# A change to a kernel

A Trainium2 kernel in Tile for eight cores. Each change is traced through the code before it is run; then its result is given, and at the end why.

## The inputs

From the reference program:

~~~python
kernel_name = 'mk_seq_preln_d1_jaxref_r2_0fa339'
~~~

The reference program's inputs, by name, type and shape, before any split over the cores:

~~~text
L0_attn_x: bfloat16 [2, 4096, 512]
L0_attn_ln_gamma: bfloat16 [512]
L0_attn_ln_beta: bfloat16 [512]
L0_attn_W_in: bfloat16 [2048, 512]
L0_attn_conv_w: bfloat16 [1024, 1, 4]
L0_attn_conv_b: bfloat16 [1024]
L0_attn_A_log: bfloat16 [1024, 16]
L0_attn_D_param: bfloat16 [1024]
L0_attn_W_xproj: bfloat16 [33, 1024]
L0_attn_W_dt: bfloat16 [1024, 33]
L0_attn_b_dt: bfloat16 [1024]
L0_attn_W_out: bfloat16 [512, 1024]
L0_ffn_cond: bfloat16 [4, 2048, 256]
L0_ffn_mask: bfloat16 [4, 2048]
L0_ffn_W_shared: bfloat16 [512, 512]
L0_ffn_W_expert: bfloat16 [512, 512]
L0_ffn_W_gate: bfloat16 [512, 7]
L0_ffn_bias: bfloat16 [512]
~~~

## The kernel

This version passes the check below.

~~~python
from concourse import mybir
import concourse.bass as bass
DT = mybir.dt
ALU = mybir.AluOpType
ACTF = mybir.ActivationFunctionType
AX = mybir.AxisListType
BF = DT.bfloat16
FP = DT.float32
T = 512
NCH = 8
NS = 16
EPS = 1e-5
CH4 = ("core_b", "hbm")
def input_shard_spec():
    return {
        "L0_attn_conv_w": (CH4, None, None),
        "L0_attn_conv_b": (CH4,),
        "L0_attn_A_log": (CH4, None),
        "L0_attn_D_param": (CH4,),
        "L0_attn_W_dt": (CH4, None),
        "L0_attn_b_dt": (CH4,),
        "L0_attn_W_xproj": (None, CH4),
        "L0_attn_W_out": (None, CH4),
    }
def kernel(tc, ins, outs):
    nc = tc.nc
    V, S, G, PE = nc.vector, nc.scalar, nc.gpsimd, nc.tensor
    x_in = ins["L0_attn_x"]
    out = outs[0]
    pid = nc.partition_id()
    b = pid // 4
    q = pid % 4
    xgd = [nc.dram_tensor(f"xgd{c}", [8, 128, 512], BF) for c in range(NCH)]
    cd = [nc.dram_tensor(f"cd{c}", [NS, T], BF) for c in range(NCH)]
    og = [nc.dram_tensor(f"og{c}", [8, 128, 512], BF) for c in range(NCH)]
    import contextlib
    with contextlib.ExitStack() as es:
        cp = es.enter_context(tc.tile_pool(name="const", bufs=1))
        pers = es.enter_context(tc.tile_pool(name="pers", bufs=1))
        wk = es.enter_context(tc.tile_pool(name="wk", bufs=2))
        sm = es.enter_context(tc.tile_pool(name="sm", bufs=4))
        ap_ = es.enter_context(tc.tile_pool(name="ap", bufs=10))
        gp = es.enter_context(tc.tile_pool(name="gp", bufs=3))
        psw = es.enter_context(tc.psum_pool(name="psw", bufs=3))
        psy = es.enter_context(tc.psum_pool(name="psy", bufs=2))
        psm = es.enter_context(tc.psum_pool(name="psm", bufs=3))
        rvd = [nc.dram_tensor(f"rvd{c}", [128, 8, 256], BF) for c in range(NCH - 1)]
        rlast = pers.tile([128, 8, 256], BF, name="rlast")
        recv = rvd + [rlast]
        xpd = [nc.dram_tensor(f"xpd{c}", [8, 32, T], BF) for c in range(NCH)]
        xpe = [nc.dram_tensor(f"xpe{c}", [8, 1, T], BF) for c in range(NCH)]
        es.enter_context(tc.manual_schedule(engines={mybir.EngineType.PE, mybir.EngineType.Activation,
                                                     mybir.EngineType.DVE, mybir.EngineType.Pool}))
        x0 = [wk.tile([128, 512], BF, name="x0", tag="xt", bufs=4) for j in range(4)]
        win = wk.tile([128, 4, 512], BF, name="win", tag="wnat", bufs=1)
        W_in = ins["L0_attn_W_in"]
        for j in range(4):
            (nc.sync, nc.scalar)[j % 2].dma_start(out=x0[j][:], in_=x_in[bass.ds(b, 1), j * 128:(j + 1) * 128, :].rearrange("o p f -> (o p) f"))
        nc.scalar.dma_start(out=win[:, 0:2, :], in_=W_in[bass.ds(q * 256, 256), :].rearrange("(m p) k -> p m k", p=128))
        nc.sync.dma_start(out=win[:, 2:4, :], in_=W_in[bass.ds(q * 256 + 1024, 256), :].rearrange("(m p) k -> p m k", p=128))
        def load(shape, src, name, eng=None, dt=BF):
            t = cp.tile(shape, dt, name=name)
            (eng or nc.sync).dma_start(out=t[:], in_=src)
            return t
        al = load([128, 2, NS], ins["L0_attn_A_log"][:].rearrange("(m p) n -> p m n", p=128), "al", nc.scalar)
        xown = [None] * 3
        for c in (1, 2):
            xown[c] = cp.tile([128, 512], BF, name=f"xown{c}")
        nc.sync.dma_start(out=xown[1][:], in_=x_in[bass.ds(b, 1), bass.ds(q * 128 + T, 128), :].rearrange("o p f -> (o p) f"))
        gam = load([128, 4], ins["L0_attn_ln_gamma"][:].rearrange("(k p) -> p k", p=128), "gam")
        bet = load([128, 4], ins["L0_attn_ln_beta"][:].rearrange("(k p) -> p k", p=128), "bet")
        cw = load([128, 2, 4], ins["L0_attn_conv_w"][:].rearrange("(m p) o k -> p m (o k)", p=128), "cw")
        cb = load([128, 2], ins["L0_attn_conv_b"][:].rearrange("(m p) -> p m", p=128), "cb")
        wxp = cp.tile([33, 256], BF, name="wxp")
        nc.sync.dma_start(out=wxp[0:32, :], in_=ins["L0_attn_W_xproj"][1:33, :])
        nc.sync.dma_start(out=wxp[32:33, :], in_=ins["L0_attn_W_xproj"][0:1, :])
        wdt = load([128, 2, 33], ins["L0_attn_W_dt"][:].rearrange("(m p) k -> p m k", p=128), "wdt")
        bdt = load([128, 2], ins["L0_attn_b_dt"][:].rearrange("(m p) -> p m", p=128), "bdt")
        dp = load([128, 2], ins["L0_attn_D_param"][:].rearrange("(m p) -> p m", p=128), "dp")
        nc.sync.dma_start(out=xown[2][:], in_=x_in[bass.ds(b, 1), bass.ds(q * 128 + 2 * T, 128), :].rearrange("o p f -> (o p) f"))
        wout = load([128, 4, 256], ins["L0_attn_W_out"][:].rearrange("(j p) d -> p j d", p=128), "wout")
        wg = load([128, 4, 7], ins["L0_ffn_W_gate"][:].rearrange("(k p) e -> p k e", p=128), "wg")
        fb = load([1, 512], ins["L0_ffn_bias"][:].rearrange("(o f) -> o f", o=1), "fb")
        idf = cp.tile([128, 128], FP, name="idf")
        ident = cp.tile([128, 128], BF, name="ident")
        G.memset(idf[:], 1.0)
        G.affine_select(out=idf[:], in_=idf[:], pattern=[[-1, 128]], compare_op=ALU.is_equal,
                        fill=0.0, base=0, channel_multiplier=1)
        mhalf = cp.tile([128, 4], FP, name="mhalf")
        V.memset(mhalf[:], -0.5)
        lgs = cp.tile([128, 8], FP, name="lgs")
        V.memset(lgs[:], -3.0e38)
        mone = cp.tile([128, 1], FP, name="mone")
        V.memset(mone[:], -1.0)
        ones1 = cp.tile([1, 128], BF, name="ones1")
        V.memset(ones1[:], 1.0)
        dmat = cp.tile([128, 65], BF, name="dmat")
        V.memset(dmat[:], 0.0)
        V.tensor_copy(out=ident[:], in_=idf[:])
        for h in range(2):
            hs = slice(h * 64, h * 64 + 64)
            V.tensor_copy(out=dmat[hs, 1:65], in_=idf[hs, hs])
            V.tensor_sub(out=dmat[hs, 0:64], in0=dmat[hs, 0:64], in1=ident[hs, hs])
        hm = cp.tile([128, 2], FP, name="hm")
        V.tensor_reduce(out=hm[:], in_=idf[:].rearrange("p (h r) -> p h r", h=2), axis=AX.X, op=ALU.add)
        drep = cp.tile([128, 65, NS], BF, name="drep")
        def ln_tiles(xts, res):
            n = len(xts)
            mv = sm.tile([128, 4, 2], FP, name="mv")
            for i, xt in enumerate(xts):
                bst = sm.tile([128, 6], FP, name="bst")
                V.bn_stats(out=bst[:], in_=xt[:])
                V.bn_aggr(out=mv[:, i, :], in_=bst[:])
            vv = sm.tile([128, 4], FP, name="vv")
            V.tensor_scalar(out=vv[:, 0:n], in0=mv[:, 0:n, 1], scalar1=1.0 + EPS, scalar2=EPS * EPS,
                            op0=ALU.mult, op1=ALU.add)
            rs = sm.tile([128, 4], FP, name="rs")
            G.tensor_tensor(out=rs[:, 0:n], in0=vv[:, 0:n], in1=mhalf[:, 0:n], op=ALU.pow)
            yield
            for i, xt in enumerate(xts):
                xn = wk.tile([128, 512], BF, name="xn")
                V.tensor_scalar(out=xn[:], in0=xt[:], scalar1=mv[:, i, 0:1], scalar2=rs[:, i:i + 1],
                                op0=ALU.subtract, op1=ALU.mult)
                tp = psm.tile([128, 4, 128], BF, name="tp", tag="mm")
                for k in range(4):
                    PE.transpose(out=tp[:, k, :], in_=xn[:, k * 128:(k + 1) * 128], identity=ident[:])
                S.copy(res[i], tp[:].rearrange("p a b -> p (a b)"))
                yield
        def f32(src, shape, name):
            t = cp.tile(shape, FP, name=name)
            V.tensor_copy(out=t[:], in_=src)
            return t
        A = cp.tile([128, 2, NS], FP, name="A")
        iA = cp.tile([128, 2, NS], FP, name="iA")
        iAb = cp.tile([128, 2, NS], BF, name="iAb")
        iAr = cp.tile([128, 2, NS], FP, name="iAr")
        wt = cp.tile([128, 4, 4, 128], BF, name="wt")
        biasx = cp.tile([128, 4], FP, name="biasx")
        cdg = cp.tile([128, 2, 4, 128], BF, name="cdg")
        idg = cp.tile([128, 2, NS, 128], BF, name="idg")
        wxT = cp.tile([128, 2, 33], BF, name="wxT")
        sel = cp.tile([128, 32], BF, name="sel")
        selF = cp.tile([128, 32], FP, name="selF")
        wdBC = cp.tile([128, 2, 128], BF, name="wdBC")
        wd0 = cp.tile([4, 2, 128], BF, name="wd0")
        iAT = cp.tile([NS, 2, 128], BF, name="iAT")
        def prep_in():
            bps = psy.tile([128, 4], FP, name="bps", tag="yp0", bufs=1)
            for k in range(4):
                tp = psm.tile([128, 4, 128], BF, name="tp", tag="mm")
                for m in range(4):
                    PE.transpose(out=tp[:, m, :], in_=win[:, m, k * 128:(k + 1) * 128], identity=ident[:])
                wraw = wk.tile([128, 4, 128], BF, name="wraw", tag="ot", bufs=2)
                S.copy(wraw[:], tp[:])
                yield
                V.tensor_scalar(out=wt[:, k, :, :], in0=wraw[:], scalar1=gamf[:, k:k + 1], scalar2=None, op0=ALU.mult)
                for m in range(4):
                    PE.matmul(bps[:, m:m + 1], lhsT=wraw[:, m, :], rhs=bet[:, k:k + 1], start=(k == 0 and m == 0),
                              stop=(k == 3 and m == 3), skip_group_check=True)
            V.tensor_copy(out=biasx[:], in_=bps[:])
        def prep_conv():
            for m in range(2):
                for k in range(4):
                    V.tensor_scalar(out=cdg[:, m, k, :], in0=ident[:], scalar1=cwf[:, m, k:k + 1], scalar2=None, op0=ALU.mult)
            tp = psm.tile([128, 2, 34], BF, name="tpx", tag="mm")
            for m in range(2):
                PE.transpose(out=tp[:, m, 0:33], in_=wxp[:, m * 128:(m + 1) * 128], identity=ident[0:33, 0:33])
            V.tensor_copy(out=wxT[:], in_=tp[:, :, 0:33])
        def prep_A():
            S.activation(A[:], al[:], ACTF.Exp)
            V.tensor_scalar(out=A[:], in0=A[:], scalar1=-1.0, scalar2=None, op0=ALU.mult)
            V.tensor_scalar(out=iA[:], in0=A[:], scalar1=1e-8, scalar2=None, op0=ALU.add)
            V.reciprocal(out=iA[:], in_=iA[:])
            V.tensor_copy(out=iAb[:], in_=iA[:])
            V.tensor_copy(out=iAr[:], in_=iAb[:])
        def prep_x():
            V.tensor_reduce(out=selF[:], in_=idf[:].rearrange("p (r n) -> p n r", n=32), axis=AX.X, op=ALU.add)
            V.tensor_copy(out=sel[:], in_=selF[:])
            rp = wk.tile([128, 2, 132], BF, name="rep", bufs=1)
            for m in range(2):
                V.tensor_copy(out=rp[:, m, 0:128].rearrange("p (r n) -> p r n", r=4),
                              in_=wdt[:, m, 1:33].unsqueeze(1).to_broadcast([128, 4, 32]))
                V.tensor_copy(out=rp[:, m, 128:132], in_=wdt[:, m, 0:1].to_broadcast([128, 4]))
            for wid, src, dst in ((128, lambda m: rp[:, m, 0:128], wdBC), (4, lambda m: rp[:, m, 128:132], wd0),
                                  (NS, lambda m: iAb[:, m, :], iAT)):
                tp = psm.tile([wid, 2, 128], BF, name="tpw", tag="mm")
                for m in range(2):
                    PE.transpose(out=tp[:, m, :], in_=src(m), identity=ident[:])
                V.tensor_copy(out=dst[:], in_=tp[:])
        woT = cp.tile([128, 2, 512], BF, name="woT")
        wsT = cp.tile([128, 4, 512], BF, name="wsT")
        weT = cp.tile([128, 4, 512], BF, name="weT")
        carry = [cp.tile([128, NS], BF, name=f"carry{m}") for m in range(2)]
        def late_weights():
            for m in range(2):
                for n in range(NS):
                    V.tensor_scalar(out=idg[:, m, n, :], in0=ident[:], scalar1=iAr[:, m, n:n + 1], scalar2=None, op0=ALU.mult)
        def ffn_weights():
            yield 0
            for i, (nm, dst) in enumerate((("L0_ffn_W_shared", wsT), ("L0_ffn_W_expert", weT))):
                src = wk.tile([128, 4, 512], BF, name="wffn", tag="wnat", bufs=1)
                nc.sync.dma_start(out=src[:], in_=ins[nm][:].rearrange("(j p) k -> p j k", p=128))
                yield 3 + i * 5
                for k in range(4):
                    tp = psm.tile([128, 4, 128], BF, name="tp", tag="mm")
                    for j in range(4):
                        PE.transpose(out=tp[:, j, :], in_=src[:, j, k * 128:(k + 1) * 128], identity=ident[:])
                    yield 4 + i * 5 + k
                    S.copy(dst[:, k, :], tp[:].rearrange("p a b -> p (a b)"))
            for m in range(2):
                tp = psm.tile([128, 4, 128], BF, name="tp", tag="mm")
                for j in range(4):
                    PE.transpose(out=tp[:, j, :], in_=wout[:, j, m * 128:(m + 1) * 128], identity=ident[:])
                yield 13 + m
                S.copy(woT[:, m, :], tp[:].rearrange("p a b -> p (a b)"))
        cc = es.enter_context(tc.collective(
            replica_groups=[list(range(8))],
            shared_outs=[t[:] for t in recv + xgd[1:] + xpd + xpe + og], sems=4 * NCH))
        sems = cc.sems
        st = [dict() for _ in range(NCH)]
        hold = [False]
        def fe0(c):
            d = st[c]
            if c < 3:
                xt = xown[c]
            else:
                xt = wk.tile([128, 512], BF, name="xt", tag="xt", bufs=4)
                nc.sync.dma_start(out=xt[:], in_=x_in[bass.ds(b, 1), bass.ds(q * 128 + c * T, 128), :].rearrange("o p f -> (o p) f"))
            yield 4
            mv = sm.tile([128, 2], FP, name="mv1")
            bst = sm.tile([128, 6], FP, name="bst")
            V.bn_stats(out=bst[:], in_=xt[:])
            yield 5
            V.bn_aggr(out=mv[:], in_=bst[:])
            yield 6
            vv = sm.tile([128, 1], FP, name="vv1")
            V.tensor_scalar(out=vv[:], in0=mv[:, 1:2], scalar1=1.0 + EPS, scalar2=EPS * EPS, op0=ALU.mult, op1=ALU.add)
            rs = sm.tile([128, 1], FP, name="rs1")
            G.tensor_tensor(out=rs[:], in0=vv[:], in1=mhalf[:, 0:1], op=ALU.pow)
            yield 12
            xn = wk.tile([128, 512], BF, name="xn")
            V.tensor_scalar(out=xn[:], in0=xt[:], scalar1=mv[:, 0:1], scalar2=rs[:, 0:1], op0=ALU.subtract, op1=ALU.mult)
            yield 13
            tp = psm.tile([128, 4, 128], BF, name="tp", tag="mm")
            for k in range(4):
                PE.transpose(out=tp[:, k, :], in_=xn[:, k * 128:(k + 1) * 128], identity=ident[:])
            yield 14
            snd = wk.tile([128, 512], BF, name="xsnd", bufs=1)
            S.copy(snd[:], tp[:].rearrange("p a b -> p (a b)"))
            n = cc.remote_dma_broadcast_einops(xgd[c][:], snd[:], remote_sem=sems[4 * c], repeat="R p f -> S R p f")
            yield 19
            cc.wait_inc(sems[4 * c], n, acquire=[xgd[c][:]])
            xnT = wk.tile([128, 4, 4, 128], BF, name="xnT", bufs=2)
            nc.sync.dma_start(out=xnT[:].rearrange("p j k t -> p j (k t)"),
                              in_=xgd[c][bass.ds(b * 4, 4)].rearrange("j p f -> p j f"))
            d["xnT"] = xnT
        def in_proj_x(c, f=None):
            d = st[c]
            yield 2
            xnT = d["xnT"]
            xpre = wk.tile([128, 2, T + 3], BF, name="xpre", bufs=2)
            d["xpre"] = xpre
            if c == 0:
                V.memset(xpre[:, :, 0:3], 0.0)
            else:
                S.copy(xpre[:, :, 0:3], st[c - 1]["xpre"][:, :, T:T + 3])
            for m in range(2):
                ps = psm.tile([128, T], FP, name="ps_in", tag="mm")
                for k in range(4):
                    PE.matmul(ps[:], lhsT=wt[:, k, m, :], rhs=xnT[:, :, k, :], start=(k == 0), stop=(k == 3))
                    if k == 1:
                        yield 2 * m + 3
                yield 2 * m + 4
                if f is not None and m == 0:
                    next(f)
                S.activation(xpre[:, m, 3:T + 3], ps[:], ACTF.Identity, bias=biasx[:, m:m + 1])
        def pre_x(c, fn=ACTF.Identity):
            d = st[c]
            yield 6
            xs = wk.tile([128, 2, T], BF, name="xs", bufs=3)
            d["xs"] = xs
            for m in range(2):
                ps = psm.tile([128, T], FP, name="ps_cv", tag="mm")
                for k in range(4):
                    PE.matmul(ps[:], lhsT=cdg[:, m, k, :], rhs=d["xpre"][:, m, k:k + T], start=(k == 0), stop=(k == 3))
                    if k == 1:
                        yield 2 * m + 7
                yield 2 * m + 8
                S.activation(xs[:, m, :], ps[:], fn, bias=cbf[:, m:m + 1])
        def pre_z(c, fn=ACTF.Identity):
            d = st[c]
            yield 10
            zs = wk.tile([128, 2, T], BF, name="zs", bufs=4)
            d["zs"] = zs
            for m in range(2):
                ps = psm.tile([128, T], FP, name="ps_z", tag="mm")
                for k in range(4):
                    PE.matmul(ps[:], lhsT=wt[:, k, 2 + m, :], rhs=d["xnT"][:, :, k, :], start=(k == 0), stop=(k == 3))
                    if k == 1:
                        yield 2 * m + 11
                yield 2 * m + 12
                S.activation(zs[:, m, :], ps[:], fn, bias=biasx[:, 2 + m:3 + m])
        def pre_dt(c, fn=ACTF.Identity):
            d = st[c]
            yield 14
            dtt = wk.tile([128, 2, T], FP, name="dtt")
            d["dt"] = dtt
            g, gD = d["g"]
            for m in range(2):
                ps = psm.tile([128, T], FP, name="ps_dt", tag="mm")
                PE.matmul(ps[:], lhsT=wdBC[:, m, :], rhs=g[:], start=True, stop=False)
                PE.matmul(ps[:], lhsT=wd0[:, m, :], rhs=gD[:], start=False, stop=True)
                yield 15 + m
                S.activation(dtt[:, m, :], ps[:], fn, bias=bdtf[:, m:m + 1])
        def act_group(cx, cz, cd_):
            yield 19
            if cx is not None:
                xs = st[cx]["xs"]
                S.activation(xs[:], xs[:], ACTF.Silu)
            for z in cz:
                zs = st[z]["zs"]
                S.activation(zs[:], zs[:], ACTF.Silu)
            if cd_ is not None:
                dtt = st[cd_]["dt"]
                S.activation(dtt[:], dtt[:], ACTF.Softplus)
                yield 26
                V.tensor_scalar(out=dtt[:], in0=dtt[:], scalar1=0.001, scalar2=None, op0=ALU.add)
                st[cd_]["dtok"] = True
        def silu_x(c):
            yield 5
            xs = st[c]["xs"]
            S.activation(xs[:], xs[:], ACTF.Silu)
        def xproj(c):
            d = st[c]
            yield 23
            xs = d["xs"]
            ps = psm.tile([33, T], FP, name="ps_xp", tag="mm")
            for m in range(2):
                PE.matmul(ps[:], lhsT=wxT[:, m, :], rhs=xs[:, m, :], start=(m == 0), stop=(m == 1))
            yield 24
            xpb = wk.tile([33, T], BF, name="xpb", bufs=1)
            S.copy(xpb[:], ps[:])
            sem = sems[4 * c + 1]
            n = cc.remote_dma_broadcast_einops(xpd[c][:], xpb[0:32, :], remote_sem=sem, repeat="R p f -> S R p f")
            n += cc.remote_dma_broadcast_einops(xpe[c][:], xpb[32:33, :], remote_sem=sem, repeat="R p f -> S R p f")
            yield 28
            cc.wait_inc(sem, n, acquire=[xpd[c][:], xpe[c][:]])
            g = wk.tile([128, T], BF, name="g")
            gd = wk.tile([4, T], BF, name="gd")
            d["g"] = [g, gd]
            nc.sync.dma_start(out=g[:], in_=xpd[c][bass.ds(b * 4, 4)].rearrange("r n t -> (r n) t"))
            nc.sync.dma_start(out=gd[:], in_=xpe[c][bass.ds(b * 4, 4)].rearrange("r n t -> (r n) t"))
        def x_tr(c):
            d = st[c]
            yield 1
            xs = d["xs"]
            tp = psm.tile([128, 4, 2, 128], BF, name="tp_xT", tag="mm")
            for i in range(4):
                for m in range(2):
                    PE.transpose(out=tp[:, i, m, :], in_=xs[:, m, i * 128:(i + 1) * 128], identity=ident[:])
            yield 2
            xT = wk.tile([128, 2, 4, 2, 128], BF, name="xT", bufs=3)
            for h in range(2):
                S.activation(xT[:, h], tp[:], ACTF.Copy, scale=hm[:, h:h + 1])
            d["xT"] = xT
        def fe2(c):
            d = st[c]
            yield 0
            g, gD = d["g"]
            psc = psm.tile([NS, T], FP, name="ps_c", tag="mm")
            PE.matmul(psc[:], lhsT=sel[:, 16:32], rhs=g[:], start=True, stop=True)
            psb = psm.tile([128, 4, NS], FP, name="ps_bt", tag="mm")
            for i in range(4):
                PE.matmul(psb[:, i, :], lhsT=g[:, i * 128:(i + 1) * 128], rhs=sel[:, 0:16], start=True, stop=True,
                          skip_group_check=True)
            yield 1
            crow = wk.tile([NS, T], BF, name="crow", bufs=1)
            S.copy(crow[:], psc[:])
            nc.sync.dma_start(out=cd[c][:], in_=crow[:])
            d["crow"] = crow
            bT = wk.tile([128, 4, NS], BF, name="bT")
            S.copy(bT[:], psb[:])
            yield 3
            bl = wk.tile([128, NS], BF, name="bl", bufs=3)
            V.tensor_tensor(out=bl[:], in0=drep[:, 64, :], in1=bT[:, 3, :], op=ALU.mult)
            d["bl"] = bl
            bd = wk.tile([128, 4, 65, NS], BF, name="bd")
            d["bd"] = bd
            for i in range(4):
                V.tensor_tensor(out=bd[:, i], in0=drep[:], in1=bT[:, i, :].unsqueeze(1).to_broadcast([128, 65, NS]), op=ALU.mult)
                yield 4 + i
        def fe3(c):
            d = st[c]
            yield 19
            g = d["g"][0]
            psb2 = psm.tile([NS, T], FP, name="ps_b", tag="mm")
            PE.matmul(psb2[:], lhsT=sel[:, 0:16], rhs=g[:], start=True, stop=True)
            yield 22
            crow = d["crow"]
            cbp = wk.tile([NS, T], BF, name="cbp", bufs=1)
            V.tensor_tensor(out=cbp[:], in0=psb2[:], in1=crow[:], op=ALU.mult)
            xg = wk.tile([128, 2, T], BF, name="xg", bufs=3)
            d["xg"] = xg
            yield 23
            for m in range(2):
                ps = psm.tile([128, T], FP, name="ps_g", tag="mm")
                PE.matmul(ps[:], lhsT=iAT[:, m, :], rhs=cbp[:], start=True, stop=True)
                yield 25 + 2 * m
                V.scalar_tensor_tensor(out=xg[:, m, :], in0=ps[:], scalar=dpf[:, m:m + 1], in1=d["xs"][:, m, :],
                                       op0=ALU.add, op1=ALU.mult)
        def load_cbc(c, ng):
            t = wk.tile([128, 4, T], BF, name="cbc", bufs=3)
            nc.sync.dma_start(out=t[:].rearrange("p n t -> p (n t)"),
                              in_=cd[c][ng * 4:ng * 4 + 4, :].rearrange("n t -> (n t)").partition_broadcast(128))
            st[c].setdefault("cbc", {})[ng] = t
        SL = [(c, ng, m, k) for c in range(NCH) for ng in range(4) for m in range(2) for k in range(4)]
        NSL = len(SL)
        LA, LW, LAG = 9, 2, 9
        at, wps, gts, cgs = {}, {}, {}, {}
        def emit_a(s):
            c, ng, m, k = SL[s]
            n = ng * 4 + k
            a = ap_.tile([128, T], FP, name="a")
            S.activation(a[:], st[c]["dt"][:, m, :], ACTF.Exp, scale=A[:, m, n:n + 1])
            at[s] = a
        def emit_w(s):
            c, ng, m, k = SL[s]
            n = ng * 4 + k
            d = st[c]
            wp = psw.tile([128, T], FP, name="wp")
            for i in range(8):
                w = 65 if i < 7 else 64
                PE.matmul(wp[:, i * 64:i * 64 + w], lhsT=d["xT"][:, i % 2, i // 2, m, :], rhs=d["bd"][:, i // 2, 0:w, n],
                          start=(i == 0), stop=(i == 7 and c == 0), skip_group_check=True)
            if c > 0:
                p = st[c - 1]
                PE.matmul(wp[:, 0:1], lhsT=p["xT"][:, 1, 3, m, :], rhs=p["bl"][:, n:n + 1],
                          start=False, stop=False, skip_group_check=True)
                PE.matmul(wp[:, 0:1], lhsT=ident[:], rhs=carry[m][:, n:n + 1], start=False, stop=True, skip_group_check=True)
            wps[s] = wp
        def emit_scan(s):
            c, ng, m, k = SL[s]
            n = ng * 4 + k
            g = s // 4
            if k == 0:
                gts[g] = gp.tile([128, 4, T], BF, name="gt")
            gt = gts[g]
            V.tensor_tensor_scan(out=gt[:, k, :], data0=wps.pop(s)[:], data1=at.pop(s)[:],
                                 initial=0.0, op0=ALU.add, op1=ALU.mult)
            if k % 2:
                if k == 1:
                    cgs[g] = gp.tile([128, 4, T], BF, name="cg", bufs=3)
                ks = slice(k - 1, k + 1)
                if c < NCH - 1:
                    G.tensor_copy(out=carry[m][:, n - 1:n + 1], in_=gt[:, ks, T - 1])
                E = V if c == NCH - 1 and ng == 3 and m == 1 else G
                E.tensor_tensor(out=cgs[g][:, ks, :], in0=gt[:, ks, :], in1=st[c]["cbc"][ng][:, ks, :], op=ALU.mult)
        def emit_y(s):
            c, ng, m, k = SL[s]
            n = ng * 4 + k
            d = st[c]
            if n == 0:
                d[("yp", m)] = psy.tile([128, T], FP, name=f"yp{m}", bufs=1)
                if m == 0:
                    d["yz"] = wk.tile([128, 2, T], BF, name="yz")
            yp = d[("yp", m)]
            PE.matmul(yp[:], lhsT=idg[:, m, n, :], rhs=cgs[s // 4][:, k, :], start=(n == 0), stop=False)
            if n == NS - 1:
                PE.matmul(yp[:], lhsT=ident[:], rhs=d["xg"][:, m, :], start=False, stop=True)
                def fin():
                    V.tensor_tensor(out=d["yz"][:, m, :], in0=yp[:], in1=d["zs"][:, m, :], op=ALU.mult)
                later.append([2, fin])
        later = []
        def run_later(all_=False):
            for e in list(later):
                e[0] -= 1
                if e[0] < 0 or all_:
                    later.remove(e)
                    e[1]()
        def be(c):
            d = st[c]
            fast = c >= NCH - 2
            last = c == NCH - 1
            xr = wk.tile([128, 512], BF, name="xr", bufs=2)
            for h in range(2):
                nc.sync.dma_start(out=xr[h * 64:(h + 1) * 64, :], in_=x_in[h, bass.ds(pid * 64 + c * T, 64), :])
            yield 15
            snd = wk.tile([128, 8, 4, 64], BF, name="snd", tag="wnat", bufs=1)
            for j in range(4):
                ps = psm.tile([128, T], FP, name="ps_o", tag="mm")
                for m in range(2):
                    PE.matmul(ps[:], lhsT=woT[:, m, j * 128:(j + 1) * 128], rhs=d["yz"][:, m, :], start=(m == 0), stop=(m == 1))
                (V.tensor_copy if last and j % 2 else S.copy)(snd[:, :, j, :], ps[:].rearrange("p (s t) -> p s t", s=8))
                yield 16 + j
            n = cc.remote_dma_broadcast_einops(recv[c][:], snd[:].rearrange("p s j t -> p s (j t)"), remote_sem=sems[4 * c + 2],
                                               rearrange="R p S f -> S p R f")
            yield 27
            cc.wait_inc(sems[4 * c + 2], n, acquire=[recv[c][:]])
            if last:
                rt = rlast
            else:
                rt = wk.tile([128, 8, 256], BF, name="rt", bufs=1)
                nc.sync.dma_start(out=rt[:], in_=recv[c][:])
            yield 30
            rv = rt[:].rearrange("p r (j t) -> p r j t", j=4)
            ps = psm.tile([128, 512], FP, name="ps_x2", tag="mm")
            PE.matmul(ps[:], lhsT=ident[:], rhs=xr[:], start=True, stop=False, skip_group_check=True)
            for h in range(2):
                for r in range(4):
                    for j in range(4):
                        PE.matmul(ps[h * 64:(h + 1) * 64, j * 128:(j + 1) * 128], lhsT=rv[:, h * 4 + r, j, :], rhs=ident[:],
                                  start=False, stop=(h == 1 and r == 3 and j == 3), skip_group_check=True)
                    if r % 2:
                        yield 30 + 2 * h + (r + 1) // 2
            x2 = wk.tile([128, 512], FP, name="x2", bufs=1)
            SE = V if fast else G
            nmu = sm.tile([128, 1], FP, name="nmu")
            rs = sm.tile([128, 1], FP, name="rs2")
            vv = sm.tile([128, 1], FP, name="vv2")
            xf = wk.tile([128, 512], BF, name="xf", bufs=1)
            if fast:
                bst = sm.tile([128, 6], FP, name="bst")
                mv = sm.tile([128, 2], FP, name="mv1")
                S.copy(x2[:], ps[:])
                V.bn_stats(out=bst[:], in_=ps[:])
                V.bn_aggr(out=mv[:], in_=bst[:])
                V.tensor_scalar(out=vv[:], in0=mv[:, 1:2], scalar1=EPS, scalar2=None, op0=ALU.add)
                G.tensor_tensor(out=rs[:], in0=vv[:], in1=mhalf[:, 0:1], op=ALU.pow)
                V.tensor_scalar(out=xf[:], in0=x2[:], scalar1=mv[:, 0:1], scalar2=rs[:, 0:1], op0=ALU.subtract, op1=ALU.mult)
            else:
                s1 = sm.tile([128, 1], FP, name="s1")
                S.activation(x2[:], ps[:], ACTF.Identity, accum_out=s1[:])
                yield 36 if fast else 36
                G.tensor_scalar(out=nmu[:], in0=s1[:], scalar1=-1.0 / 512, scalar2=None, op0=ALU.mult)
                yield 36 if fast else 38
                jk = wk.tile([128, 512], BF, name="jk", bufs=1)
                s2 = sm.tile([128, 1], FP, name="s2")
                S.activation(jk[:], x2[:], ACTF.Square, bias=nmu[:], accum_out=s2[:])
                yield 36 if fast else 40
                G.tensor_scalar(out=vv[:], in0=s2[:], scalar1=1.0 / 512, scalar2=EPS, op0=ALU.mult, op1=ALU.add)
                G.tensor_tensor(out=rs[:], in0=vv[:], in1=mhalf[:, 0:1], op=ALU.pow)
                G.tensor_scalar(out=xf[:], in0=x2[:], scalar1=nmu[:, 0:1], scalar2=rs[:, 0:1], op0=ALU.add, op1=ALU.mult)
            yield 36 if fast else 45
            tp = psm.tile([128, 4, 128], BF, name="tp", tag="mm")
            for k in range(4):
                PE.transpose(out=tp[:, k, :], in_=xf[:, k * 128:(k + 1) * 128], identity=ident[:])
            yield 37 if fast else 46
            xfT = wk.tile([128, 4, 128], BF, name="xfT", bufs=1)
            S.copy(xfT[:], tp[:])
            yield 38 if fast else 47
            pg = psm.tile([128, 7], FP, name="ps_gate", tag="mm")
            for k in range(4):
                PE.matmul(pg[:], lhsT=xfT[:, k, :], rhs=wg[:, k, :], start=(k == 0), stop=(k == 3))
            yield 39 if fast else 48
            lg = lgs
            S.copy(lg[:, 0:7], pg[:])
            p1 = psm.tile([128, 512], FP, name="ps_sh", tag="mm")
            for k in range(4):
                PE.matmul(p1[:], lhsT=xfT[:, k, :], rhs=wsT[:, k, :], start=(k == 0), stop=False)
                if k == 1:
                    yield 40 if fast else 49
            PE.matmul(p1[:], lhsT=ones1[:], rhs=fb[:], start=False, stop=True)
            if not fast:
                yield 52
            m8 = sm.tile([128, 8], FP, name="m8")
            V.max(out=m8[:], in_=lg[:])
            nm = sm.tile([128, 1], FP, name="nm")
            SE.tensor_scalar(out=nm[:], in0=m8[:, 0:1], scalar1=-1.0, scalar2=None, op0=ALU.mult)
            yield 41 if fast else 54
            e2 = sm.tile([128, 2], FP, name="e2")
            S.activation(e2[:], m8[:, 0:2], ACTF.Exp, bias=nm[:])
            sh = wk.tile([128, 512], FP, name="sh", bufs=1)
            S.copy(sh[:], p1[:])
            p2 = psm.tile([128, 512], FP, name="ps_ex", tag="mm")
            for k in range(4):
                PE.matmul(p2[:], lhsT=xfT[:, k, :], rhs=weT[:, k, :], start=(k == 0), stop=(k == 3))
                if k == 1:
                    yield 42 if fast else 55
            yield 43 if fast else 56
            den = sm.tile([128, 1], FP, name="den")
            SE.tensor_tensor(out=den[:], in0=e2[:, 0:1], in1=e2[:, 1:2], op=ALU.add)
            if fast:
                V.reciprocal(out=den[:], in_=den[:])
            else:
                G.tensor_tensor(out=den[:], in0=den[:], in1=mone[:], op=ALU.pow)
            ew = sm.tile([128, 2], FP, name="ew")
            SE.tensor_scalar(out=ew[:], in0=e2[:], scalar1=den[:, 0:1], scalar2=None, op0=ALU.mult)
            wsum = sm.tile([128, 1], FP, name="wsum")
            SE.tensor_tensor(out=wsum[:], in0=ew[:, 0:1], in1=ew[:, 1:2], op=ALU.add)
            SE.tensor_tensor(out=sh[:], in0=sh[:], in1=x2[:], op=ALU.add)
            yield 44 if fast else 60
            ot = wk.tile([128, 512], BF, name="ot")
            V.scalar_tensor_tensor(out=ot[:], in0=p2[:], scalar=wsum[:, 0:1], in1=sh[:], op0=ALU.mult, op1=ALU.add)
            n = cc.remote_dma_broadcast_einops(og[c][:], ot[:], remote_sem=sems[4 * c + 3], repeat="R p f -> S R p f")
            yield 48 if fast else 65
            cc.wait_inc(sems[4 * c + 3], n, acquire=[og[c][:]])
            for h in range(2):
                nc.sync.dma_start(out=out[h, c * T:(c + 1) * T, :].rearrange("(r p) f -> r p f", r=8),
                                  in_=og[c][:, h * 64:(h + 1) * 64, :])
        def run(g):
            for _ in g:
                pass
        xnT0 = wk.tile([128, 4, 4, 128], BF, name="xnT", bufs=2)
        ln0 = ln_tiles(x0, [xnT0[:, j].rearrange("p a b -> p (a b)") for j in range(4)])
        st[0]["xnT"] = xnT0
        f1 = fe0(1)
        f2 = fe0(2)
        next(ln0)
        prep_A()
        gamf = f32(gam[:], [128, 4], "gamf")
        for k in range(4):
            next(f1)
        cwf = f32(cw[:], [128, 2, 4], "cwf")
        cbf = f32(cb[:], [128, 2], "cbf")
        pi = prep_in()
        for k in range(4):
            next(pi)
            next(ln0)
        run(pi)
        run(ln0)
        next(f1)
        next(f1)
        run(in_proj_x(0, f1))
        prep_conv()
        run(pre_x(0, ACTF.Silu))
        bdtf = f32(bdt[:], [128, 2], "bdtf")
        dpf = f32(dp[:], [128, 2], "dpf")
        for k in range(4):
            next(f2)
        prep_x()
        V.tensor_copy(out=drep[:], in_=dmat[:].unsqueeze(2).to_broadcast([128, 65, NS]))
        xp0 = xproj(0)
        for k in range(3):
            next(xp0)
        run(f1)
        run(pre_z(0, ACTF.Silu))
        run(x_tr(0))
        late_weights()
        run(xp0)
        run(fe2(0))
        run(pre_dt(0, ACTF.Softplus))
        V.tensor_scalar(out=st[0]["dt"][:], in0=st[0]["dt"][:], scalar1=0.001, scalar2=None, op0=ALU.add)
        st[0]["dtok"] = True
        next(f2)
        next(f2)
        next(f2)
        run(in_proj_x(1))
        for ng in range(3):
            load_cbc(0, ng)
        run(f2)
        streams = []
        def step(s):
            for e in list(streams):
                while e[0] <= s:
                    try:
                        e[0] = e[2] + next(e[1])
                    except StopIteration:
                        streams.remove(e)
                        break
        def start(g, base):
            streams.append([base + next(g), g, base])
        next_a = next_w = 0
        for c in range(NCH):
            B = c * 32
            o = [0] * 10
            if c == 0:
                start(fe3(0), -18)
                start(pre_x(1), -6)
                start(silu_x(1), 0)
                start(xproj(1), -14)
                start(pre_z(1), 2)
                o = [16, 9, 2, 2, 6, 4, 2, 3, 2, 0]
            if c + 1 < NCH:
                start(fe2(c + 1), B + o[0])
                start(x_tr(c + 1), B + o[1])
            if c + 2 < NCH:
                start(in_proj_x(c + 2), B + o[2])
                start(pre_x(c + 2), B + o[3])
                start(pre_z(c + 2), B + o[4])
            if c + 1 < NCH:
                start(pre_dt(c + 1), B + o[5])
                zz = [cz for cz in ((1, 2) if c == 0 else (c + 2,)) if cz < NCH]
                start(act_group(c + 2 if c + 2 < NCH else None, zz, c + 1), B + o[6])
                start(fe3(c + 1), B + o[7])
            if c + 2 < NCH:
                start(xproj(c + 2), B + o[8])
            if c + 3 < NCH:
                start(fe0(c + 3), B + o[9])
            if c == 1:
                start(ffn_weights(), B)
            if c > 0:
                start(be(c - 1), B)
            for j in range(32):
                s = B + j
                while next_w < NSL and next_w <= s + LW and (next_w // 32 == c or j >= 32 - LW):
                    emit_w(next_w)
                    next_w += 1
                while next_a < NSL and next_a <= s + LA and "dtok" in st[SL[next_a][0]]:
                    emit_a(next_a)
                    next_a += 1
                step(s)
                emit_scan(s)
                run_later()
                if j % 8 == 3 and s > 8:
                    nxt = c * 4 + j // 8 + 2
                    if nxt < NCH * 4:
                        load_cbc(nxt // 4, nxt % 4)
                if s >= LAG:
                    emit_y(s - LAG)
        for s in range(NSL - LAG, NSL):
            emit_y(s)
            run_later(True)
            step(NSL + s - NSL + LAG)
        step(10 ** 6)
        start(be(NCH - 1), 0)
        step(10 ** 6)
~~~

## The check

Each version is built for the chip and then run in the instruction-level simulator with its race detector on. The run must end, and the outputs must be finite and agree with the reference within bounds. A version can fail by a data race, a semaphore race, a deadlock, NaN or inf, wrong values, a read of memory that it has not written, or a refusal by the build. The simulator fills memory that was never written with NaN and refuses most reads of bytes that still belong to an earlier tile. Tile gives a tile its slot at its first write; tiles of one tag take their slots in the order in which the code first writes them, while other ready work may be reordered; a deadlock over slots is found when the kernel is built.

## Change 1, to the kernel above

~~~diff
--- before.py
+++ after.py
@@ -194,7 +194,7 @@
         def late_weights():
             for m in range(2):
                 for n in range(NS):
-                    V.tensor_scalar(out=idg[:, m, n, :], in0=ident[:], scalar1=iAr[:, m, n:n + 1], scalar2=None, op0=ALU.mult)
+                    G.tensor_scalar(out=idg[:, m, n, :], in0=ident[:], scalar1=iAr[:, m, n:n + 1], scalar2=None, op0=ALU.mult)
         def ffn_weights():
             yield 0
             for i, (nm, dst) in enumerate((("L0_ffn_W_shared", wsT), ("L0_ffn_W_expert", weT))):
@@ -360,8 +360,11 @@
                     PE.transpose(out=tp[:, i, m, :], in_=xs[:, m, i * 128:(i + 1) * 128], identity=ident[:])
             yield 2
             xT = wk.tile([128, 2, 4, 2, 128], BF, name="xT", bufs=3)
-            for h in range(2):
-                S.activation(xT[:, h], tp[:], ACTF.Copy, scale=hm[:, h:h + 1])
+            S.activation(xT[:, 0], tp[:], ACTF.Copy, scale=hm[:, 0:1])
+            if c == 0:
+                V.tensor_scalar(out=xT[:, 1], in0=tp[:], scalar1=hm[:, 1:2], scalar2=None, op0=ALU.mult)
+            else:
+                S.activation(xT[:, 1], tp[:], ACTF.Copy, scale=hm[:, 1:2])
             d["xT"] = xT
         def fe2(c):
             d = st[c]
@@ -632,19 +635,30 @@
         xp0 = xproj(0)
         for k in range(3):
             next(xp0)
+        late_weights()
         run(f1)
         run(pre_z(0, ACTF.Silu))
-        run(x_tr(0))
-        late_weights()
-        run(xp0)
-        run(fe2(0))
-        run(pre_dt(0, ACTF.Softplus))
-        V.tensor_scalar(out=st[0]["dt"][:], in0=st[0]["dt"][:], scalar1=0.001, scalar2=None, op0=ALU.add)
-        st[0]["dtok"] = True
         next(f2)
         next(f2)
+        run(x_tr(0))
+        run(xp0)
+        fe20 = fe2(0)
+        for k in range(3):
+            next(fe20)
         next(f2)
-        run(in_proj_x(1))
+        next(fe20)
+        dt0 = pre_dt(0, ACTF.Softplus)
+        for k in range(3):
+            next(dt0)
+        dtt0 = st[0]["dt"]
+        V.tensor_scalar(out=dtt0[:, 0, :], in0=dtt0[:, 0, :], scalar1=0.001, scalar2=None, op0=ALU.add)
+        run(fe20)
+        run(dt0)
+        V.tensor_scalar(out=dtt0[:, 1, :], in0=dtt0[:, 1, :], scalar1=0.001, scalar2=None, op0=ALU.add)
+        st[0]["dtok"] = True
+        ip1 = in_proj_x(1)
+        for k in range(4):
+            next(ip1)
         for ng in range(3):
             load_cbc(0, ng)
         run(f2)
@@ -664,6 +678,7 @@
             B = c * 32
             o = [0] * 10
             if c == 0:
+                streams.append([0, ip1, 0])
                 start(fe3(0), -18)
                 start(pre_x(1), -6)
                 start(silu_x(1), 0)
~~~

### Trace

1. The hunks, in order.
- `late_weights`: 32 writes to `idg` move from `V` to `G`.
- `x_tr`: the `h` loop is unrolled. For `c == 0` the second half of `xT` comes from `V.tensor_scalar` on PSUM `tp` (psm, tag "mm").
- Prologue: `late_weights` moves ahead of `run(f1)`. `f2`, `fe2(0)`, `pre_dt(0)` are interleaved, and the 0.001 add is split by `m`. `in_proj_x(1)` becomes `ip1`, advanced by four `next` calls only.
- Main loop, `c == 0`: `streams.append([0, ip1, 0])`.

2. `late_weights` on Pool. The operands are `ident` (bf16 SBUF), the scalar `iAr[:, m, n:n + 1]` (fp32 SBUF) and `idg` (bf16 SBUF). No PSUM operand appears, which is what the Trainium skill's PSUM page forbids to GpSimd. `G.tensor_scalar(out=xf[:], ..., scalar1=nmu[:, 0:1], ...)` already uses a pointer scalar on this engine. `iAr` is written in `prep_A()` and `ident` near the top, both before the moved call. The first reader is `emit_y(0)`, emitted at s = 9. The call now stands after `f2`'s `pow` on Pool (four `next(f2)` earlier), so that `pow` is not held behind it. Legal and ordered.

3. `x_tr(0)` on two engines. `xT[:, 1]` and `tp` are both [128, 4, 2, 128]; `hm[:, 1:2]` is an fp32 per-partition scalar, and the 0/1 mask gives the same values. ScalarE and VectorE now both read one PSUM bank. Could that collide? The framework orders any two engines on one bank of one tensor, and `S.copy(x2[:], ps[:])` beside `V.bn_stats(out=bst[:], in_=ps[:])` is the same pairing. No conflict.

4. The `mm` slots, three of them. The second of the new `next(f2)` calls writes `tp` (slot 1). `x_tr(0)` writes `tp_xT` (slot 2). The second `next(fe20)` writes `psc` (slot 3) and then `psb`. The copy that frees slot 1 comes only with the third new `next(f2)`, after `S.copy(crow[:], psc[:])` and `S.copy(bT[:], psb[:])`. Were slots strictly rotated, `psb` would wait for that copy, which stands behind `bT`'s copy on ScalarE: a cycle. Does rotation hold? In `be`, `p1` is written after offset 48 and copied after 54, while the next chunk's `be` writes `ps_o` at offsets 15 to 18, that is 47 to 50 on the older clock, each copied at once. Rotation would block that code in the same way, and it passes. Slots therefore come from whatever is free. `psb` takes slot 2, freed once the two `tp_xT` readers finish; neither stands behind `psb` in its queue. Live at most: `tp`, `psc`, `psb`. No deadlock.

5. `f2`, counted. Four earlier calls stop at 12. The new ones stop at 13 (`xn`), 14 (transposes) and 19 (copy and broadcast); `run(f2)` then waits and loads `xnT`. `xsnd` has `bufs=1`: `f2`'s copy waits for `f1`'s send, which `next(f)` in `in_proj_x(0, f1)` issued and `run(f1)` awaited. `xnT` has two slots; the third tile takes that of `xnT0`, whose readers, `in_proj_x(0)` and `pre_z(0)`, are already emitted. Semaphore indices are unchanged.

6. `fe20` and `dt0`. `fe20` stops at 0, 1, 3, then 4 (`bl`, `bd[:, 0]`); `run(fe20)` writes `bd[:, 1]` to `bd[:, 3]`. `drep` was written earlier. `dt0` stops at 14, 15, 16; its third call has emitted `S.activation(dtt[:, 0, :], ...)`, so the add on `dtt0[:, 0, :]` follows its writer. `run(dt0)` writes half 1 before the second add. `dtok` is set after both. `crow` is stored to `cd[0]` before `load_cbc(0, ng)`. All in order.

7. `ip1`, counted through `in_proj_x(1)`:
- call 1: stops at `yield 2`;
- call 2: `xpre` allocated, `S.copy(xpre[:, :, 0:3], ...)`, m = 0 matmuls k = 0, 1, stops at 3;
- call 3: m = 0, k = 2, 3, stops at 4;
- call 4: `S.activation(xpre[:, 0, 3:T + 3], ...)`, m = 1, k = 0, 1, stops at 5.
Left over: m = 1, k = 2, 3, then `yield 2 * m + 4` = 6, then the activation into `xpre[:, 1, 3:515]`.

8. When does the rest run? The entry is [0, ip1, 0]. In `step(0)`, `e[0] = e[2] + next(e[1])` runs the k = 2, 3 matmuls and sets e[0] = 0 + 6 = 6. The loop `while e[0] <= s` stops there. The activation that fills `xpre[:, 1, 3:515]` is emitted in `step(6)`.

9. When is that half read? `start(pre_x(1), -6)` takes `yield 6`, so e[0] = 0.
- step 0: m = 0, k = 0, 1 read `xpre[:, 0, ...]`, written; `yield 7` gives e[0] = 1.
- step 1: k = 2, 3; `yield 8` gives 2.
- step 2: activation of `xs` half 0, then m = 1: `PE.matmul(ps[:], lhsT=cdg[:, 1, k, :], rhs=d["xpre"][:, 1, k:k + T], ...)` for k = 0, 1; `yield 9` gives 3.
- step 3: m = 1, k = 2, 3.
The matmuls on `xpre[:, 1, 0:512]` are thus emitted four steps ahead of the write to columns 3 to 514.

10. Could anything else have filled those bytes, or could the read wait for the write? Dependencies follow trace order, so the later activation becomes a write after these reads, not their producer. PE and ScalarE are under `manual_schedule`, which leaves their order as written. `xpre` has `bufs=2` and a tag of its own: chunk 0 still holds its slot when chunk 1's tile is first written, as that first write copies from `st[0]["xpre"]`. Chunk 1 therefore sits in the second slot, in whose half 1 only columns 0 to 2 have been written. The 509 other columns read by k = 0 have never been written.

11. Afterwards the conv result would go through `xs` half 1, `silu_x(1)` at step 5 and `xproj(1)` at step 9, so NaN would spread to every core. That is a consequence of the same read.

12. Weighing. Steps 2 to 6 close; the slot question in step 4 is the nearest of them and rests on `be`. Steps 7 to 10 give a fault that is certain on every schedule: `pre_x(1)` reads half 1 of `xpre` before `ip1` has written it. The forecast is a failure by a read of never-written SBUF, with NaN as the symptom that would follow.

Verdict before the run: it reads memory that it has not written, or goes out of bounds (chance of passing: 4 in 100).

### Result

The version read memory that it had not written, or went out of bounds.

~~~text
concourse.bass_interp.WorkerFailure: Worker process crashed during simulation: 1 (exit code 1), 2 (exit code 1), 3 (exit code 1), 4 (exit code 1), 5 (exit code 1), 6 (exit code 1), 7 (exit code 1), 8 (exit code 1)
Worker 1 raised RuntimeError: Attempt to read data for sbuf tensor xpre_528 (id: 101) accessed memory that's partially uninitialized
(The other workers' errors are in this exception's `raised`, and on stderr.)
~~~

## Trying a fix

Steps 8 to 10 found it: `xpre_528` is partially uninitialized because `streams.append([0, ip1, 0])` puts the half-1 activation at step 6, after `pre_x(1)` at step 2 and `in_proj_x(2)`'s column copy at step 4. Base -5 brings it to step 1.

~~~diff
--- before.py
+++ after.py
@@ -679,5 +679,5 @@
             o = [0] * 10
             if c == 0:
-                streams.append([0, ip1, 0])
+                streams.append([0, ip1, -5])
                 start(fe3(0), -18)
                 start(pre_x(1), -6)
~~~

`step(0)` emits the last two matmuls and sets the entry to 6 - 5 = 1. `step(1)` emits the activation, before both readers. At most three `mm` tiles are then live: `ps_in`, `ps_cv` and `ps_b`, and `ps_in`'s reader precedes `ps_b`'s first write. The split projection and early start stay. A later fault hidden by the first crash is the remaining risk, though the moved prologue orders its writers before its readers, so a pass is likely. Chance of passing: 91 in 100.

The patched version passed the check.

The patch cures the fault: half 1 is now emitted in step 1, ahead of both readers, and the simulator run passed, though the patched version was not run on a chip. Every hunk of the change stays. What it gives up is five steps of delay for the last activation. Another place to mend is the prologue, where one more `next(ip1)` reaches the final `yield`; with the base left at 0, `step(0)` would then emit the activation.

## Why change 1 failed

Dependencies follow the order in which the code emits the instructions. A reader emitted before its writer does not wait for it; the writer waits for the reader instead. That is how Tile tracks accesses, and the two runs bear it out.

In the passing kernel `run(in_proj_x(1))` finished both halves before any stream began.

A chip would be harmed too: the convolution would take whatever bytes lay there (not run).

The trace in hindsight. The forecast was right. Steps 7 to 10 decided it: the four calls, the resume value 6 and the reads in steps 2 and 3 all recount correctly, as do the 509 unwritten columns. The trace did not list `in_proj_x(2)`, which copies the last columns of the same tile in step 4.

Step 5 is false in "and `run(f1)` awaited" (the send is issued where it says), and in "`run(f2)` then waits". `cc.wait_inc` executes no wait: it declares a count, and later accesses to `xgd[c]` wait for it. The reuse of `xsnd` rests on slot release instead.

Step 4 inferred from `be` that slots are not strictly rotated. The patched version keeps that interleaving, so the doubts over slots, the Pool `idg` writes and the split `xT` copy are settled for the simulator, as parts of one passing run and not one by one. The NaN spread of step 11 was not run.

To carry over. When a generator that used to be run to its end is handed over half finished to a step scheduler, list every write that remains after the `yield` at which it stands, and compare the step at which each is emitted with the step at which each reader of those bytes is emitted.
